# Second layer norm moved from the FFN group phase into the attention steps: Vector normalises into a full-size buffer, GpSimd computes the inverse deviation, ScalarE stages each group for the transposes

A Trainium2 kernel in raw Bass, reviewed for correctness before it was run.

## The reference

~~~python
import numpy as np
import jax
import jax.numpy as jnp
def _softmax(x, axis=-1):
    return jax.nn.softmax(x, axis=axis)
def _gelu(x):
    return jax.nn.gelu(x, approximate=True)
def _silu(x):
    return jax.nn.silu(x)
def _sigmoid(x):
    return jax.nn.sigmoid(x)
def _layernorm(x, axis=-1, eps=1e-05):
    m = jnp.mean(x, axis=axis, keepdims=True)
    v = jnp.var(x, axis=axis, keepdims=True)
    return (x - m) / jnp.sqrt(v + eps)
def _scatter_add(tgt, idx, src, axis=0):
    return tgt.at[idx].add(src)
def _segment_sum(src, seg, n):
    return jax.ops.segment_sum(src, seg, n)
kernel_name = 'mk_xattn_ffn_d1_seqx_r8_b8fdf1'
def setup_inputs(seed: int=0):
    np.random.seed(seed)
    _w = jnp.asarray
    def _rec_inputs():
        import jax
        import jax.numpy as jnp
        _rk = jax.random.key(seed)
        x = -0.0002928 + 1 * jax.random.normal(jax.random.fold_in(_rk, 1), (64, 64, 128), jnp.float32)
        _lenS = 64 - jax.random.randint(jax.random.fold_in(_rk, 7), (64,), 0, max(1, 64 // 4) + 1, jnp.int32)
        _lenS2 = 64 - jax.random.randint(jax.random.fold_in(_rk, 8), (64,), 0, max(1, 64 // 4) + 1, jnp.int32)
        _ctx_1024P = jax.random.normal(jax.random.fold_in(_rk, 11), (64, 16, 128), jnp.float32)
        _ctx_1024c = jax.random.dirichlet(jax.random.fold_in(_rk, 511), 0.3 * jnp.ones((16,), jnp.float32), (64, 64))
        _ctx_1024t = jnp.einsum('bsk,bkd->bsd', _ctx_1024c, _ctx_1024P)
        _ctx_1024t = _ctx_1024t * jax.lax.rsqrt(jnp.mean(jnp.square(_ctx_1024t)) + 1e-12) * 0.953939
        ctx_1024 = -1.39393e-06 + 0.999914 * (_ctx_1024t + 0.3 * jax.random.normal(jax.random.fold_in(_rk, 611), (64, 64, 128), jnp.float32))
        return (x, ctx_1024)
    x, ctx_1024 = _rec_inputs()
    def _L0_xattn_setup():
        import jax, jax.numpy as jnp
        import numpy as np
        DIM = 128
        H = 16
        DH = DIM // H
        EPS = 1.1920928955078125e-07
        def _rms_norm(t, gamma):
            var = jnp.mean(jnp.square(t), axis=-1, keepdims=True)
            return t * jax.lax.rsqrt(var + EPS) * gamma
        key = jax.random.key(seed)
        ks = jax.random.split(key, 6)
        b, n, m = (2, 256, 256)
        x = jax.random.normal(ks[0], (b, n, DIM), dtype=jnp.float32)
        c = jax.random.normal(ks[1], (b, m, DIM), dtype=jnp.float32)
        Wq = jax.random.normal(ks[2], (DIM, DIM), dtype=jnp.float32) * 0.02
        bq = jnp.zeros((DIM,), dtype=jnp.float32)
        Wkv = jax.random.normal(ks[3], (2 * DIM, DIM), dtype=jnp.float32) * 0.02
        bkv = jnp.zeros((2 * DIM,), dtype=jnp.float32)
        q_gamma = jnp.ones((DH,), dtype=jnp.float32)
        k_gamma = jnp.ones((DH,), dtype=jnp.float32)
        return {'x': x, 'c': c, 'Wq': Wq, 'bq': bq, 'Wkv': Wkv, 'bkv': bkv, 'q_gamma': q_gamma, 'k_gamma': k_gamma}
    _L0_xattn_all = _L0_xattn_setup()
    _L0_xattn_in = {k: v for k, v in _L0_xattn_all.items() if k in ('Wq', 'bq', 'Wkv', 'bkv', 'q_gamma', 'k_gamma')}
    del _L0_xattn_all
    def _L0_ffn_setup():
        import jax, jax.numpy as jnp
        import numpy as np
        MANT_BITS = 8
        _PWL_X = jnp.linspace(-4.0, 4.0, 33, dtype=jnp.float32)
        _PWL_Y = 0.5 * _PWL_X * (1.0 + jax.lax.erf(_PWL_X / jnp.sqrt(jnp.float32(2.0))))
        def float2fix(x, mantissa_bits):
            s = jnp.float32(2.0 ** mantissa_bits)
            q = jnp.round(x * s) / s
            return x + jax.lax.stop_gradient(q - x)
        def pwlin_gelu_basic(x, mantissa_bits_in, mantissa_bits_out):
            xq = float2fix(x, mantissa_bits_in)
            y = jnp.interp(xq, _PWL_X, _PWL_Y)
            y = jnp.where(xq > 4.0, xq, jnp.where(xq < -4.0, jnp.float32(0.0), y))
            return float2fix(y, mantissa_bits_out)
        key = jax.random.key(seed)
        k_x, k_w1, k_b1, k_w2, k_b2 = jax.random.split(key, 5)
        dim, ff_dim = (128, 512)
        B, S = (32, 64)
        sc1 = 1.0 / np.sqrt(dim)
        sc2 = 1.0 / np.sqrt(ff_dim)
        return {'x': jax.random.normal(k_x, (B, S, dim), dtype=jnp.float32), 'w1': jax.random.uniform(k_w1, (dim, ff_dim), jnp.float32, -sc1, sc1), 'b1': jax.random.uniform(k_b1, (ff_dim,), jnp.float32, -sc1, sc1), 'w2': jax.random.uniform(k_w2, (ff_dim, dim), jnp.float32, -sc2, sc2), 'b2': jax.random.uniform(k_b2, (dim,), jnp.float32, -sc2, sc2)}
    _L0_ffn_all = _L0_ffn_setup()
    _L0_ffn_in = {k: v for k, v in _L0_ffn_all.items() if k in ('w1', 'b1', 'w2', 'b2')}
    del _L0_ffn_all
    return {'x': x, 'ctx_1024': ctx_1024, 'L0_xattn_Wq': _L0_xattn_in['Wq'], 'L0_xattn_bq': _L0_xattn_in['bq'], 'L0_xattn_Wkv': _L0_xattn_in['Wkv'], 'L0_xattn_bkv': _L0_xattn_in['bkv'], 'L0_xattn_q_gamma': _L0_xattn_in['q_gamma'], 'L0_xattn_k_gamma': _L0_xattn_in['k_gamma'], 'L0_ffn_w1': _L0_ffn_in['w1'], 'L0_ffn_b1': _L0_ffn_in['b1'], 'L0_ffn_w2': _L0_ffn_in['w2'], 'L0_ffn_b2': _L0_ffn_in['b2']}
def reference(x, ctx_1024, L0_xattn_Wq, L0_xattn_bq, L0_xattn_Wkv, L0_xattn_bkv, L0_xattn_q_gamma, L0_xattn_k_gamma, L0_ffn_w1, L0_ffn_b1, L0_ffn_w2, L0_ffn_b2):
    import jax
    import jax.numpy as jnp
    def _L0_xattn_ref(x, c, Wq, bq, Wkv, bkv, q_gamma, k_gamma):
        import jax, jax.numpy as jnp
        import numpy as np
        DIM = 128
        H = 16
        DH = DIM // H
        EPS = 1.1920928955078125e-07
        def _rms_norm(t, gamma):
            var = jnp.mean(jnp.square(t), axis=-1, keepdims=True)
            return t * jax.lax.rsqrt(var + EPS) * gamma
        b, n, _ = x.shape
        m = c.shape[1]
        q = x @ Wq.T + bq
        q = q.reshape(b, n, H, DH).transpose(0, 2, 1, 3)
        kv = c @ Wkv.T + bkv
        kv = kv.reshape(b, m, H, DH, 2).transpose(0, 2, 1, 3, 4)
        k = kv[..., 0]
        v = kv[..., 1]
        q = _rms_norm(q, q_gamma)
        k = _rms_norm(k, k_gamma)
        scale = 1.0 / jnp.sqrt(jnp.asarray(DH, dtype=q.dtype))
        scores = jnp.einsum('bhnd,bhmd->bhnm', q, k) * scale
        attn = jax.nn.softmax(scores, axis=-1)
        out = jnp.einsum('bhnm,bhmd->bhnd', attn, v)
        out = out.transpose(0, 2, 1, 3).reshape(b, n, H * DH)
        return out
    def _L0_ffn_ref(x, w1, b1, w2, b2):
        import jax, jax.numpy as jnp
        import numpy as np
        MANT_BITS = 8
        _PWL_X = jnp.linspace(-4.0, 4.0, 33, dtype=jnp.float32)
        _PWL_Y = 0.5 * _PWL_X * (1.0 + jax.lax.erf(_PWL_X / jnp.sqrt(jnp.float32(2.0))))
        def float2fix(x, mantissa_bits):
            s = jnp.float32(2.0 ** mantissa_bits)
            q = jnp.round(x * s) / s
            return x + jax.lax.stop_gradient(q - x)
        def pwlin_gelu_basic(x, mantissa_bits_in, mantissa_bits_out):
            xq = float2fix(x, mantissa_bits_in)
            y = jnp.interp(xq, _PWL_X, _PWL_Y)
            y = jnp.where(xq > 4.0, xq, jnp.where(xq < -4.0, jnp.float32(0.0), y))
            return float2fix(y, mantissa_bits_out)
        h = jnp.einsum('bsd,df->bsf', x, w1) + b1
        h = float2fix(h, MANT_BITS)
        h = pwlin_gelu_basic(h, MANT_BITS, MANT_BITS)
        h = float2fix(h, MANT_BITS)
        out = jnp.einsum('bsf,fd->bsd', h, w2) + b2
        return float2fix(out, MANT_BITS)
    x = x + _L0_xattn_ref(_layernorm(x, axis=-1), ctx_1024, L0_xattn_Wq, L0_xattn_bq, L0_xattn_Wkv, L0_xattn_bkv, L0_xattn_q_gamma, L0_xattn_k_gamma)
    x = x + _L0_ffn_ref(_layernorm(x, axis=-1), L0_ffn_w1, L0_ffn_b1, L0_ffn_w2, L0_ffn_b2)
    return x
_drawn_inputs = setup_inputs
def setup_inputs(seed=0):
    import zlib
    import numpy as np
    out = dict(_drawn_inputs(seed))
    spreads = {'L0_xattn_bq': (0.0, 0.387),
     'L0_xattn_bkv': (0.0, 0.1),
     'L0_xattn_q_gamma': (1.0, 0.6),
     'L0_xattn_k_gamma': (1.0, 0.6)}
    factors = {'L0_ffn_b1': 3.306}
    for name, (base, spread) in spreads.items():
        noise = np.random.default_rng([zlib.crc32(name.encode()), seed]).standard_normal(out[name].shape)
        drawn = base * np.exp(spread * noise) if base else spread * noise
        out[name] = jnp.asarray(drawn.astype(out[name].dtype))
    for name, factor in factors.items():
        out[name] = (out[name] * factor).astype(out[name].dtype)
    return out
~~~

## The kernel before

This version passed the check below.

Parts that the change does not touch are left out, as marked.

~~~python
from contextlib import ExitStack
import numpy as np
import concourse.bass as bass
from concourse import mybir
F32 = mybir.dt.float32
F16 = mybir.dt.float16
I32 = mybir.dt.int32
ALU = mybir.AluOpType
ACT = mybir.ActivationFunctionType
AX = mybir.AxisListType
P = 128
BATCH, SEQ, DIM = 64, 64, 128
TOKENS = BATCH * SEQ
HEADS, DH = 16, 8
FF = 512
TILES = TOKENS // P
STEPS = TILES // 2
PAIRS = HEADS // 2
ROWS = 32
KT = HEADS * ROWS // P
VW = 16
GT = 4
GROUPS = TILES // GT
GTOK = GT * P
CH = FF // P
UNITS = 2
UW = CH // UNITS * GTOK
SAFE_SCORE = 60.0
LOWEST_SHIFT = -60000.0
LN_EPS = 1e-5
RMS_EPS = 1.1920928955078125e-07
FIX = 256.0
ROUND = 12582912.0
SEG = 64
def xattn_ffn(nc, x_d, ctx_d, wq_d, bq_d, wkv_d, bkv_d, gq_d, gk_d, w1_d, b1_d, w2_d, b2_d, out_d):
# ... lines 36 to 42 left out
    ctx = ExitStack()
    with ctx:
        def sb(name, shape, dt=F32):
            return ctx.enter_context(nc.sbuf_tensor(name, shape, dt))
        def ps(name, shape, dt=F32):
            return ctx.enter_context(nc.psum_tensor(name, shape, dt))
        ident = sb("ident", [P, P])
        ident16 = sb("ident16", [P, P], F16)
        ones16 = sb("ones16", [P, P], F16)
        ln_eps = sb("ln_eps", [P, GT])
        minus_half = sb("minus_half", [P, GT])
        minus_one = sb("minus_one", [P, GT])
        rms_eps = sb("rms_eps", [P, 1])
        round_c = sb("round_c", [P, 1])
        round_out = sb("round_out", [P, 1])
        gelu_lo = sb("gelu_lo", [P, 1])
        gelu_hi = sb("gelu_hi", [P, 1])
        wq_raw = sb("wq_raw", [P, DIM])
        wkv_raw = sb("wkv_raw", [P, 2, DIM])
        wqT = sb("wqT", [P, DIM])
        wkT = sb("wkT", [P, HEADS, DH])
# ... lines 64 to 71 left out
        B_Q, B_K, B_1, B_2, B_END = 0, DIM, 2 * DIM, 2 * DIM + FF, 3 * DIM + FF
        b_rows = sb("b_rows", [3, B_END])
        b_rest = sb("b_rest", [3, B_END])
        b_hi = sb("b_hi", [3, B_END], F16)
        b_mid = sb("b_mid", [3, B_END], F16)
        b_pick = sb("b_pick", [3, B_END])
        b_parts = sb("b_parts", [P, B_END], F16)
        x_all = sb("x_all", [P, TOKENS])
        c_in = [sb(f"c_in{k}", [P, 2, DIM]) for k in range(2)]
        stats = sb("stats", [P, GT, 6])
        moments = sb("moments", [P, GT, 2])
        var_eps = sb("var_eps", [P, GT])
        rstd = sb("rstd", [P, GT])
        minus_mean = sb("minus_mean", [P, GT])
        shift = sb("shift", [P, GT])
        xn = sb("xn", [P, 2, DIM])
        xcT = sb("xcT", [P, 2, 2, P])
        qk_sq = sb("qk_sq", [P, 2, 2, DIM])
        ms = sb("ms", [P, 4 * HEADS])
        ms_ln = sb("ms_ln", [P, 4 * HEADS])
        rms_inv = sb("rms_inv", [P, 4 * HEADS])
        qk_hat = sb("qk_hat", [P, 2, 2, DIM])
        parts = sb("parts", [P, 2, 2, HEADS, 4, DH], F16)
        partsT = [sb(f"partsT{t}", [P, 2, KT, P], F16) for t in range(2)]
# ... lines 96 to 124 left out
            return banks_s[i // 2][:, 512 * (i % 2):512 * (i % 2 + 1)]
        names = """wqkv_loaded small_loaded ffw_loaded identity_set identity_ready consts_set consts_ready
            b_zeroed v_zeroed parts_zeroed blocks_set w_transposed w_ready setup_dve gqk_ready bqk_ready ffn_ready
            x_loaded c_loaded c_free ln_stats ln_moments ln_var ln_rstd xn_centred xn_ready
            in_t in_t_copied qk_proj qk_squared ms_ready ms_logged rms_ready qk_normed q_scaled
            hi_ready hi2_ready lo_ready parts_t parts_t_copied0 parts_t_copied1 scores_ready probs_ready v_proj v_evac
            pv_done outT_copied out_back den_ready attn_ready x1_ready
            bound_sq_ready g_done g_loaded g_stats g_moments g_var g_rstd g_centred g_xn g_in_t g_in_copied
            g_qk g_squared g_ms g_logged g_rms g_normed g_scaled g_high g_parts_t g_parts_copied g_scores g_max
            f_stats f_moments f_var f_neg f_rstd f_shift xn2_ready x2_t x2_t_copied h_proj hz_ready
            seg_ready frac_ready glo_ready ghi_ready rise_ready slope0_done slope1_done gelu0_done gelu1_done actq0_ready actq1_ready
            actq0_used ff_proj ffr_ready y_ready y_stored""".split()
        S = {n: ctx.enter_context(nc.semaphore(n)) for n in names}
        def wait(eng, name, value):
            if not isinstance(value, int) or value > 0:
                eng.wait_ge(S[name], value)
        def wait_alone(eng, name, value):
            wait(eng, name, value)
            if not isinstance(value, int):
                eng.nop(nofuse=True)
        block = ctx.enter_context(nc.Block())
        SAFE_BITS = int(np.float32((SAFE_SCORE / DH) ** 2).view(np.int32))
        def guarded(eng, tile_stages):
            eng.wait_ge(S["bound_sq_ready"], 1)
            bits = eng.value_load(bound_sq[0:1, 0:1].bitcast(I32))
            with eng.If(bits > SAFE_BITS):
                with eng.Fori(0, TILES) as t:
                    tile_stages(t)
                eng.wait_ge(S["g_done"], TILES + 1)
        def tok(step_or_group, tile, tiles_per):
            return bass.ds((step_or_group * tiles_per + tile) * P, P)
        LOOP_FROM, LOOP_TO = 2, STEPS - 4
        F_FROM, F_TO = 2, GROUPS - 3
        @block.sync
        def _(sp):
            def load_x(s):
                wait(sp, "x_loaded", s * 16)
                sp.dma_start(x_all[:, bass.ds(s * 2 * P, 2 * P)].rearrange("p (t d) -> p t d", t=2),
                             x_tok[:, bass.ds(s * 2, 2), :]).then_inc(S["x_loaded"], 16)
            def load_c(s, par):
                wait(sp, "c_loaded", s * 16)
                wait(sp, "c_free", s * 16 if not isinstance(s, int) or s > 1 else 0)
                sp.dma_start(c_in[par][:], c_tok[:, bass.ds(s * 2, 2), :]).then_inc(S["c_loaded"], 16)
            load_x(0)
            load_c(0, 0)
# ... lines 170 to 189 left out
            with sp.Fori(0, GROUPS) as g:
                sp.wait_ge(S["y_ready"], g + 1)
                sp.dma_start(out_tok[:, bass.ds(g * GT, GT), :], y_out[:].rearrange("p (t d) -> p t d", t=GT)).then_inc(S["y_stored"], 16)
            sp.wait_ge(S["y_stored"], 16 * GROUPS)
        @block.gpsimd
        def _(pool):
            g = nc.gpsimd
            g.memset(ident[:], 0.0).then_inc(S["identity_set"], 1)
            pool.wait_ge(S["identity_set"], 1)
            g.affine_select(out=ident[:], in_=ident[:], compare_op=ALU.not_equal, fill=1.0, base=0,
                            pattern=[[-1, P]], channel_multiplier=1).then_inc(S["identity_ready"], 1)
            g.memset(ln_eps[:], LN_EPS).then_inc(S["consts_set"], 1)
            g.memset(minus_half[:], -0.5).then_inc(S["consts_set"], 1)
            g.memset(minus_one[:], -1.0).then_inc(S["consts_set"], 1)
            pool.wait_ge(S["consts_set"], 3)
            def layer_norm(out, x, n, sems, count):
                var_done, rstd_done, centred, done = (S[name] for name in sems)
                g.tensor_tensor(var_eps[:, 0:n], moments[:, 0:n, 1], ln_eps[:, 0:n], ALU.add).then_inc(var_done, 1)
                g.tensor_tensor(out, x.rearrange("p (t d) -> p t d", t=n),
                                moments[:, 0:n, 0:1].to_broadcast([P, n, DIM]), ALU.subtract).then_inc(centred, 1)
                pool.wait_ge(var_done, count)
                g.tensor_tensor(rstd[:, 0:n], var_eps[:, 0:n], minus_half[:, 0:n], ALU.pow).then_inc(rstd_done, 1)
                pool.wait_ge(centred, count)
                pool.wait_ge(rstd_done, count)
                g.tensor_tensor(out, out, rstd[:, 0:n].unsqueeze(2).to_broadcast([P, n, DIM]), ALU.mult).then_inc(done, 1)
            def norm_x(s):
                wait(pool, "ln_moments", 2 * s + 2)
                wait(pool, "in_t", s)
                layer_norm(xn[:], x_all[:, bass.ds(s * 2 * P, 2 * P)], 2, ("ln_var", "ln_rstd", "xn_centred", "xn_ready"), s + 1)
            def scale_q(s):
                wait(pool, "qk_normed", s + 1)
                q = qk_hat[:, :, 0, :].rearrange("p t (h d) -> p t h d", d=DH)
                g.tensor_tensor(q, q, gqk[:, :].unsqueeze(1).unsqueeze(1).to_broadcast([P, 2, HEADS, DH]),
                                ALU.mult).then_inc(S["q_scaled"], 1)
            def lows(s):
                wait(pool, "hi_ready", s + 1)
                wait(pool, "parts_t", 2 * s)
                for which, slot in ((0, 1), (1, 2)):
                    g.tensor_tensor(parts[:, :, which, :, slot, :],
                                    qk_hat[:, :, which, :].rearrange("p t (h d) -> p t h d", d=DH),
                                    parts[:, :, which, :, 0, :], ALU.subtract).then_inc(S["lo_ready"], 1)
            def residual(s):
                wait(pool, "attn_ready", 2 * (s + 1))
                xs = x_all[:, bass.ds(s * 2 * P, 2 * P)]
                g.tensor_tensor(xs, xs, attn[:], ALU.add).then_inc(S["x1_ready"], 1)
            def step(s):
                if runs(s + 2, STEPS):
                    norm_x(s + 2)
                if runs(s + 1, STEPS):
                    scale_q(s + 1)
                    lows(s + 1)
                if runs(s - 1, STEPS):
                    residual(s - 1)
            g.tensor_copy(ident16[:], ident[:]).then_inc(S["consts_ready"], 1)
            g.memset(ones16[:], 1.0).then_inc(S["consts_ready"], 1)
            step(-2)
            g.memset(parts[:, :, :, :, :, :].rearrange("p t q h s d -> p (t q h s d)"), 0.0).then_inc(S["parts_zeroed"], 1)
            pool.wait_ge(S["parts_zeroed"], 1)
            for t in range(2):
                g.memset(parts[:, t, 1, :, 3, 0:1].rearrange("p h e -> p (h e)"), 1.0).then_inc(S["parts_zeroed"], 1)
            pool.wait_ge(S["v_zeroed"], 2)
            for k in range(2):
                for half in range(2):
                    wait(pool, "blocks_set", 2 * k + half)
                    g.memset(v_blk[k][64 * half:64 * half + 64, :, :, half, DH:DH + 1].rearrange("p b q e -> p b (q e)"), 1.0).then_inc(S["blocks_set"], 1)
            pool.wait_ge(S["blocks_set"], 4)
            pool.wait_ge(S["gqk_ready"], 1)
            def guard(t):
                pool.wait_ge(S["g_moments"], t + 1)
                layer_norm(xn_guard[:], x_guard[:], 1, ("g_var", "g_rstd", "g_centred", "g_xn"), t + 1)
            guarded(pool, guard)
            for s in range(-1, LOOP_FROM):
                step(s)
            with pool.Fori(LOOP_FROM // 2, LOOP_TO // 2) as j:
                step(2 * j)
                step(2 * j + 1)
            for s in range(LOOP_TO, STEPS - 1):
                step(s)
            def f_norm(gr):
                wait(pool, "f_moments", GT * (gr + 1))
                wait(pool, "xn2_ready", GT * gr)
                g.tensor_tensor(var_eps[:], moments[:, :, 1], ln_eps[:], ALU.add).then_inc(S["f_var"], 1)
                g.tensor_tensor(minus_mean[:], moments[:, :, 0], minus_one[:], ALU.mult).then_inc(S["f_neg"], 1)
                pool.wait_ge(S["f_var"], gr + 1)
                g.tensor_tensor(rstd[:], var_eps[:], minus_half[:], ALU.pow).then_inc(S["f_rstd"], 1)
                pool.wait_ge(S["f_neg"], gr + 1)
                pool.wait_ge(S["f_rstd"], gr + 1)
                g.tensor_tensor(shift[:], minus_mean[:], rstd[:], ALU.mult).then_inc(S["f_shift"], 1)
            def f_rise(gr, u):
                n = UNITS * gr + u
                wait(pool, "ghi_ready", n + 1)
                wait(pool, "glo_ready", n + 1)
                wait(pool, ("actq0_ready", "actq1_ready")[u], gr)
                g.tensor_tensor(rise[u][:], g_hi[u][:], g_lo[u][:], ALU.subtract).then_inc(S["rise_ready"], 1)
            def f_interpolate1(gr):
                wait(pool, "slope1_done", gr + 1)
                g.tensor_tensor(rise[1][:], g_lo[1][:], rise[1][:], ALU.add).then_inc(S["gelu1_done"], 1)
            def group(gr):
                if runs(gr, GROUPS):
                    f_rise(gr, 0)
                    f_rise(gr, 1)
                if runs(gr + 3, GROUPS):
                    f_norm(gr + 3)
                if runs(gr, GROUPS):
                    f_interpolate1(gr)
            group(-3)
            step(STEPS - 1)
            group(-2)
            group(-1)
            step(STEPS)
            for gr in range(0, F_FROM):
                group(gr)
            with pool.Fori(F_FROM, F_TO) as gr:
                group(gr)
            for gr in range(F_TO, GROUPS):
                group(gr)
        @block.scalar
        def _(act):
            a = nc.scalar
            for dst, src in ((wq_raw[:], wq_d), (wkv_raw[:], wkv_v)):
# ... lines 310 to 316 left out
            def copy_in(s):
                wait(act, "in_t", s + 1)
                wait(act, "v_proj", s)
                a.activation(xcT[:].rearrange("p a t n -> p (a t n)"), bank_in[:], ACT.Copy).then_inc(S["in_t_copied"], 1)
            def square(s):
                wait(act, "qk_proj", s + 1)
                wait(act, "ms_ready", s)
                a.activation(qk_sq[:].rearrange("p t q d -> p (t q d)"), bank_qk[:], ACT.Square).then_inc(S["qk_squared"], 1)
            def rms(s):
                wait(act, "ms_ready", s + 1)
                a.activation(ms_ln[:], ms[:], ACT.Ln, bias=rms_eps[:], scale=1.0 / DH).then_inc(S["ms_logged"], 1)
                wait(act, "ms_logged", s + 1)
                wait(act, "qk_normed", s)
                a.activation(rms_inv[:], ms_ln[:], ACT.Exp, scale=-0.5).then_inc(S["rms_ready"], 1)
            def copy_parts(s):
                wait(act, "parts_t", 2 * s + 1)
                wait(act, "scores_ready", 4 * s)
                a.activation(partsT[0][:].rearrange("p q k n -> p (q k n)"), bank_qkT[:], ACT.Copy).then_inc(S["parts_t_copied0"], 1)
            def copy_outT(s):
                wait(act, "pv_done", s + 1)
                wait(act, "out_back", s)
                a.activation(outT[:].rearrange("p t g n -> p (t g n)"), bank_o[:], ACT.Copy).then_inc(S["outT_copied"], 1)
            def exps(s, i):
                wait(act, "scores_ready", 4 * s + i + 1)
                wait(act, "pv_done", s)
                a.activation(probs[i][:].rearrange("p t g n -> p (t g n)"), bank_s(i), ACT.Exp).then_inc(S["probs_ready"], 1)
            def step(s):
                if runs(s + 1, STEPS):
                    square(s + 1)
# ... lines 346 to 360 left out
            def guard(t):
                act.wait_ge(S["g_in_t"], t + 1)
                a.activation(xcT[:, :, 0, :], bank_in[:, 0:2 * P].rearrange("p (a n) -> p a n", a=2), ACT.Copy).then_inc(S["g_in_copied"], 1)
                act.wait_ge(S["g_qk"], t + 1)
                a.activation(qk_sq[:, 0, :, :].rearrange("p q d -> p (q d)"), bank_qk[:, 0:2 * DIM], ACT.Square).then_inc(S["g_squared"], 1)
                act.wait_ge(S["g_ms"], t + 1)
                a.activation(ms_ln[:, 0:2 * HEADS], ms[:, 0:2 * HEADS], ACT.Ln, bias=rms_eps[:], scale=1.0 / DH).then_inc(S["g_logged"], 1)
                act.wait_ge(S["g_logged"], t + 1)
                a.activation(rms_inv[:, 0:2 * HEADS], ms_ln[:, 0:2 * HEADS], ACT.Exp, scale=-0.5).then_inc(S["g_rms"], 1)
                act.wait_ge(S["g_parts_t"], t + 1)
                a.activation(partsT[0][:].rearrange("p q k n -> p (q k n)"), bank_qkT[:], ACT.Copy).then_inc(S["g_parts_copied"], 1)
            guarded(act, guard)
            for s in range(-2, LOOP_FROM):
                step(s)
            with act.Fori(LOOP_FROM // 2, LOOP_TO // 2) as j:
                step(2 * j)
                step(2 * j + 1)
            for s in range(LOOP_TO, STEPS):
                step(s)
            def copy_x2(gr):
                wait(act, "x2_t", gr + 1)
                wait(act, "h_proj", UNITS * gr)
                a.activation(x2T[:], bank_in[:], ACT.Copy).then_inc(S["x2_t_copied"], 1)
            def norm_x2(gr):
                wait(act, "f_shift", gr + 1)
                wait(act, "x2_t", gr)
                for t in range(GT):
                    a.activation(xn2[:, t, :], x_all[:, tok(gr, t, GT)], ACT.Identity,
                                 bias=shift[:, t:t + 1], scale=rstd[:, t:t + 1]).then_inc(S["xn2_ready"], 1)
            def round_hidden(gr, u):
                n = UNITS * gr + u
                wait(act, "h_proj", n + 1)
                wait(act, "frac_ready", n - 1)
                a.activation(hz[u][:], banks_s[u][:], ACT.Identity, bias=round_c[:]).then_inc(S["hz_ready"], 1)
            def gelu(gr, u):
                n = UNITS * gr + u
                wait(act, "seg_ready", n + 1)
                wait(act, ("gelu0_done", "gelu1_done")[u], gr)
                wait(act, "rise_ready", n - 1)
                a.activation(g_lo[u][:], seg0[u][:], ACT.Gelu, bias=gelu_lo[:], scale=1.0 / FIX).then_inc(S["glo_ready"], 1)
                a.activation(g_hi[u][:], seg0[u][:], ACT.Gelu, bias=gelu_hi[:], scale=1.0 / FIX).then_inc(S["ghi_ready"], 1)
            def round_out_ff(gr):
                wait(act, "ff_proj", gr + 1)
                wait(act, "y_ready", gr)
                a.activation(ffr[:], bank_o[:], ACT.Identity, bias=round_out[:]).then_inc(S["ffr_ready"], 1)
            def group(gr):
                if runs(gr, GROUPS):
                    gelu(gr, 0)
                    gelu(gr, 1)
                if runs(gr + 2, GROUPS):
                    norm_x2(gr + 2)
                if runs(gr + 1, GROUPS):
                    round_hidden(gr + 1, 0)
                if runs(gr + 2, GROUPS):
                    copy_x2(gr + 2)
                if runs(gr + 1, GROUPS):
                    round_hidden(gr + 1, 1)
                if runs(gr - 1, GROUPS):
                    round_out_ff(gr - 1)
            group(-2)
# ... lines 421 to 429 left out
        def _(dve):
# ... lines 431 to 438 left out
            def ln_statistics(s):
                wait(dve, "x_loaded", (s + 1) * 16)
                for t in range(2):
                    v.bn_stats(stats[:, t, :], x_all[:, tok(s, t, 2)]).then_inc(S["ln_stats"], 1)
            def ln_aggregate(s):
                wait(dve, "xn_ready", s)
                wait_alone(dve, "ln_stats", 2 * s + 2)
                for t in range(2):
                    v.bn_aggr(moments[:, t, :], stats[:, t, :]).then_inc(S["ln_moments"], 1)
            def mean_square(s):
                wait(dve, "qk_squared", s + 1)
                wait(dve, "ms_logged", s)
                v.tensor_reduce(ms[:], qk_sq[:].rearrange("p t q (h d) -> p (t q h) d", d=DH), AX.X, ALU.add).then_inc(S["ms_ready"], 1)
            def normalise(s):
                wait(dve, "rms_ready", s + 1)
                wait(dve, "lo_ready", 2 * s)
                wait(dve, "hi2_ready", 3 * s)
                v.tensor_tensor(qk_hat[:].rearrange("p t q (h d) -> p (t q h) d", d=DH),
                                bank_qk[:].rearrange("p (e d) -> p e d", d=DH),
                                rms_inv[:].unsqueeze(2).to_broadcast([P, 4 * HEADS, DH]), ALU.mult).then_inc(S["qk_normed"], 1)
            def highs(s):
                if isinstance(s, int) and s == 0:
# ... lines 461 to 465 left out
                v.tensor_copy(parts[:, :, 0, :, 3, 0].rearrange("p t (k i) -> p t k i", i=4),
                              minus_max[:, bass.ds(s * 2 * HEADS, 2 * HEADS)].rearrange("p (t i k) -> p t k i", t=2, i=4)).then_inc(S["hi2_ready"], 1)
                for which, slot in ((0, 2), (1, 1)):
                    v.tensor_copy(parts[:, :, which, :, slot, :],
# ... lines 470 to 474 left out
            def bias_v(s, par):
                wait(dve, "v_proj", s + 1)
                wait(dve, "pv_done", s - 1)
                for half in range(2):
                    rows = slice(64 * half, 64 * half + 64)
                    v.tensor_tensor(v_blk[par][rows, :, :, half, 0:DH],
                                    bank_in[rows, 0:4 * 64].rearrange("p (b q d) -> p b q d", b=4, d=DH),
                                    bv_rep[rows, :, :, :].rearrange("p i g d -> p (i g) d").unsqueeze(1).to_broadcast([64, 4, PAIRS, DH]),
                                    ALU.add).then_inc(S["v_evac"], 1)
            def heads_out(s):
                wait(dve, "out_back", s + 1)
                wait(dve, "x1_ready", s)
                o = bank_o[:].rearrange("p (a i h e) -> p a i h e", i=4, h=2, e=VW)
                v.reciprocal(den_inv[:], bank_o[:].rearrange("p (c e) -> p c e", e=VW)[:, :, DH]).then_inc(S["den_ready"], 1)
                wait(dve, "den_ready", s + 1)
                for half in range(2):
                    v.tensor_tensor(attn[:].rearrange("p (a h i d) -> p a h i d", h=2, i=4, d=DH)[:, :, half],
                                    o[:, :, :, half, 0:DH],
                                    den_inv[:].rearrange("p (a i h) -> p a i h", i=4, h=2)[:, :, :, half].unsqueeze(3).to_broadcast([P, 4, 4, DH]),
                                    ALU.mult).then_inc(S["attn_ready"], 1)
            def step(s, par):
                if runs(s + 1, STEPS):
                    mean_square(s + 1)
                    normalise(s + 1)
                if runs(s, STEPS):
                    copy_parts(s)
                if runs(s + 1, STEPS):
                    bias_v(s + 1, 1 - par)
                    highs(s + 1)
                if runs(s - 1, STEPS):
                    heads_out(s - 1)
                if runs(s + 3, STEPS):
                    ln_statistics(s + 3)
                    ln_aggregate(s + 3)
            step(-3, 1)
            dve.wait_ge(S["w_transposed"], 1)
            v.tensor_copy(wqT[:], bank_qk[:, 0:DIM]).then_inc(S["w_ready"], 1)
            for gg in range(2):
                kvT = bank_qk[:, DIM + DIM * gg:2 * DIM + DIM * gg].rearrange("p (h d e) -> p h d e", d=DH, e=2)
# ... lines 514 to 523 left out
            def bias_parts(cols, ready):
# ... lines 525 to 530 left out
                v.scalar_tensor_tensor(b_parts[0:3, cols], b_rest[:, cols], ident[0:3, 2:3], b_pick[:, cols],
                                       ALU.mult, ALU.add).then_inc(S[ready], 1)
            dve.wait_ge(S["small_loaded"], 16 * 4)
            dve.wait_ge(S["identity_ready"], 1)
            dve.wait_ge(S["b_zeroed"], 1)
            kv = bkv_rep[:].rearrange("p (h d e) -> p h d e", d=DH, e=2)
            setup(v.tensor_tensor(gqk[:], gq_rep[:], gk_rep[:], ALU.mult))
            v.tensor_scalar(gqk[:], gqk[:], float(DH) ** -0.5, None, ALU.mult).then_inc(S["gqk_ready"], 1)
            dve.wait_ge(S["gqk_ready"], 1)
            setup(v.tensor_tensor(gqk_sq[:], gqk[:], gqk[:], ALU.mult))
# ... lines 541 to 548 left out
            def guard(t):
                dve.wait_ge(S["g_loaded"], 2 * 16 * t + 32)
                v.bn_stats(stats[:, 0, :], x_guard[:]).then_inc(S["g_stats"], 1)
                wait_alone(dve, "g_stats", t + 1)
                v.bn_aggr(moments[:, 0, :], stats[:, 0, :]).then_inc(S["g_moments"], 1)
                dve.wait_ge(S["g_squared"], t + 1)
                v.tensor_reduce(ms[:, 0:2 * HEADS], qk_sq[:, 0, :, :].rearrange("p q (h d) -> p (q h) d", d=DH), AX.X, ALU.add).then_inc(S["g_ms"], 1)
                dve.wait_ge(S["g_rms"], t + 1)
                hat = qk_hat[:, 0, :, :].rearrange("p q (h d) -> p (q h) d", d=DH)
                v.tensor_tensor(hat, bank_qk[:, 0:2 * DIM].rearrange("p (e d) -> p e d", d=DH),
                                rms_inv[:, 0:2 * HEADS].unsqueeze(2).to_broadcast([P, 2 * HEADS, DH]), ALU.mult).then_inc(S["g_normed"], 1)
                dve.wait_ge(S["g_normed"], t + 1)
                q = hat[:, 0:HEADS, :]
                v.tensor_tensor(q, q, gqk[:, :].unsqueeze(1).to_broadcast([P, HEADS, DH]), ALU.mult).then_inc(S["g_scaled"], 1)
                dve.wait_ge(S["g_scaled"], t + 1)
                v.tensor_copy(parts[:, 0, :, :, 0, :].rearrange("p q h d -> p (q h) d"), hat).then_inc(S["g_high"], 1)
# ... lines 565 to 570 left out
                v.tensor_scalar(minus_max[:, bass.ds(t * HEADS, HEADS)], row_max[:].rearrange("p i k -> p (i k)"),
                                -1.0, LOWEST_SHIFT, ALU.mult, ALU.max).then_inc(S["g_done"], 1)
            dve.wait_ge(S["xn_ready"], 1)
            dve.wait_ge(S["parts_zeroed"], 3)
            guarded(dve, guard)
            def ffn_weights():
                dve.wait_ge(S["ffw_loaded"], 16 * 4)
                v.tensor_scalar(w1[:], w1[:], FIX, None, ALU.mult).then_inc(S["ffn_ready"], 1)
                setup(v.tensor_scalar(b_rows[:, B_1:B_2], b_rows[:, B_1:B_2], FIX, None, ALU.mult))
                bias_parts(slice(B_1, B_END), "ffn_ready")
            for s in range(-2, LOOP_FROM):
                step(s, s % 2)
            with dve.Fori(LOOP_FROM // 2, LOOP_TO // 2) as j:
                step(2 * j, 0)
                step(2 * j + 1, 1)
            for s in range(LOOP_TO, STEPS - 1):
                step(s, s % 2)
            def f_statistics(gr):
                wait(dve, "f_moments", GT * gr)
                wait(dve, "x1_ready", GT // 2 * (gr + 1))
                for t in range(GT):
                    v.bn_stats(stats[:, t, :], x_all[:, tok(gr, t, GT)]).then_inc(S["f_stats"], 1)
            def f_aggregate(gr):
                wait(dve, "f_shift", gr)
                wait_alone(dve, "f_stats", GT * (gr + 1))
                for t in range(GT):
                    v.bn_aggr(moments[:, t, :], stats[:, t, :]).then_inc(S["f_moments"], 1)
            def f_segment(gr, u):
                n = UNITS * gr + u
                wait(dve, "hz_ready", n + 1)
                wait(dve, "ghi_ready", n - 1)
                v.tensor_scalar(seg0[u][:].bitcast(I32), hz[u][:].bitcast(I32), -SEG, None, ALU.bitwise_and).then_inc(S["seg_ready"], 1)
            def f_fraction(gr, u):
                wait(dve, f"slope{u}_done", gr)
                v.tensor_scalar(frac[u][:], hz[u][:].bitcast(I32), SEG - 1, None, ALU.bitwise_and).then_inc(S["frac_ready"], 1)
            def f_slope(gr, u):
                wait(dve, "rise_ready", UNITS * gr + u + 1)
                wait(dve, "frac_ready", UNITS * gr + u + 1)
                v.scalar_tensor_tensor(rise[u][:], rise[u][:], 1.0 / SEG, frac[u][:], ALU.mult, ALU.mult).then_inc(S[f"slope{u}_done"], 1)
            def f_interpolate0(gr):
                wait(dve, "slope0_done", gr + 1)
                v.tensor_tensor(rise[0][:], g_lo[0][:], rise[0][:], ALU.add).then_inc(S["gelu0_done"], 1)
            def f_round(gr, u):
                wait(dve, f"gelu{u}_done", gr + 1)
                wait(dve, ("actq0_used", "ff_proj")[u], gr)
                v.tensor_scalar(act_q[u][:].rearrange("p c n -> p (c n)"), rise[u][:], ROUND / FIX, ROUND / FIX, ALU.add, ALU.subtract).then_inc(S[f"actq{u}_ready"], 1)
            def f_out(gr):
                wait(dve, "ffr_ready", gr + 1)
                wait(dve, "y_stored", 16 * gr)
                v.scalar_tensor_tensor(y_out[:], ffr[:], ROUND / FIX, x_all[:, bass.ds(gr * GTOK, GTOK)],
                                       ALU.subtract, ALU.add).then_inc(S["y_ready"], 1)
            def group(gr):
                if runs(gr - 2, GROUPS):
                    f_out(gr - 2)
                if runs(gr + 3, GROUPS):
                    f_statistics(gr + 3)
                    f_aggregate(gr + 3)
                if runs(gr - 1, GROUPS):
                    f_round(gr - 1, 1)
                if runs(gr, GROUPS):
                    f_slope(gr, 0)
                    f_interpolate0(gr)
                if runs(gr + 1, GROUPS):
                    f_segment(gr + 1, 0)
                if runs(gr, GROUPS):
                    f_slope(gr, 1)
                if runs(gr + 1, GROUPS):
                    f_fraction(gr + 1, 0)
                if runs(gr, GROUPS):
                    f_round(gr, 0)
                if runs(gr + 1, GROUPS):
                    f_segment(gr + 1, 1)
                    f_fraction(gr + 1, 1)
            dve.wait_ge(S["xn_ready"], STEPS)
            group(-3)
            step(STEPS - 1, 1)
            group(-2)
            ffn_weights()
            group(-1)
            step(STEPS, 0)
            for gr in range(0, F_FROM):
                group(gr)
            with dve.Fori(F_FROM, F_TO) as gr:
                group(gr)
            for gr in range(F_TO, GROUPS + 2):
                group(gr)
        @block.tensor
        def _(pe):
            t_ = nc.tensor
            pe.wait_ge(S["wqkv_loaded"], 16 * 2)
# ... lines 661 to 664 left out
            last.then_inc(S["w_transposed"], 1)
            def bias(bank, b0, width, times):
                t_.matmul(bank.rearrange("p (t d) -> p t d", t=times), ones16[:],
                          b_parts[:, b0:b0 + width].unsqueeze(1).to_broadcast([P, times, width]), start=True, stop=False)
            def transpose_in(s, par):
# ... lines 670 to 673 left out
                last.then_inc(S["c_free"], 32 if isinstance(s, int) and s == 0 else 16)
                wait(pe, "xn_ready", s + 1)
                for t in range(2):
                    last = t_.transpose(bank_in[:, P * t:P * t + P], xn[:, t, :], ident[:])
# ... lines 678 to 796 left out
                    pe.wait_ge(S["parts_zeroed"], 3)
                    pe.wait_ge(S["blocks_set"], 4)
                step(s, s % 2)
            with pe.Fori(LOOP_FROM // 2, LOOP_TO // 2) as j:
                step(2 * j, 0)
                step(2 * j + 1, 1)
            for s in range(LOOP_TO, STEPS):
                step(s, s % 2)
            def transpose_x2(gr):
                wait(pe, "xn2_ready", GT * (gr + 1))
                wait(pe, "x2_t_copied", gr)
                for t in range(GT):
                    last = t_.transpose(bank_in[:, P * t:P * t + P], xn2[:, t, :], ident[:])
                last.then_inc(S["x2_t"], 1)
            def hidden(gr, u):
                n = UNITS * gr + u
                wait(pe, "x2_t_copied", gr + 1)
                wait(pe, "hz_ready", n - 1)
                for c in range(CH // UNITS):
                    f0 = P * (CH // UNITS * u + c)
                    out = banks_s[u][:, GTOK * c:GTOK * (c + 1)]
                    t_.matmul(out, b_parts[:, B_1 + f0:B_1 + f0 + P], ones_row[:], start=True, stop=False)
                    last = t_.matmul(out, w1[:, f0:f0 + P], x2T[:], start=False, stop=True)
                last.then_inc(S["h_proj"], 1)
            ones_row = ones16[:, 0:1].to_broadcast([P, GTOK])
            def down(gr, u):
# ... lines 823 to 832 left out
                last.then_inc(S[("actq0_used", "ff_proj")[u]], 1)
            def group(gr):
                if runs(gr + 1, GROUPS):
                    hidden(gr + 1, 0)
# ... lines 837 to 858 left out
_INS = ['x', 'ctx_1024', 'L0_xattn_Wq', 'L0_xattn_bq', 'L0_xattn_Wkv', 'L0_xattn_bkv', 'L0_xattn_q_gamma',
        'L0_xattn_k_gamma', 'L0_ffn_w1', 'L0_ffn_b1', 'L0_ffn_w2', 'L0_ffn_b2']
_OUTS = [((BATCH, SEQ, DIM), 'float32')]
def kernel(**inputs):
# ... lines 863 to 868 left out
    for name in _INS:
        a = _np.ascontiguousarray(inputs[name])
        arrays[f"in_{name}_dram"] = a
        args.append(nc.dram_tensor(f"in_{name}_dram", a.shape, _mybir.dt.from_np(a.dtype), kind="ExternalInput").ap())
    for i, (shape, dtype) in enumerate(_OUTS):
        dt = _mybir.dt.from_np(_np.dtype(dtype))
        args.append(nc.dram_tensor(f"out_{i}_dram", shape, dt, kind="ExternalOutput").ap())
# ... lines 876 to 879 left out
~~~

## The change

The second layer norm was computed per FFN group, on the critical path of the FFN phase. The change runs it two steps behind the attention pipeline: Vector takes statistics of the finished residual rows, GpSimd forms `rstd2` by `pow`, and Vector writes the normalised rows to `xn2_all`. ScalarE then only copies one group into `xn2` for the PE transposes. Because the FFN no longer looks three groups ahead, `F_TO` grows to `GROUPS - 2`, and the drain gains one extra step to finish the last pair of tiles.

~~~diff
--- before.py
+++ after.py
@@ -48,11 +48,10 @@
             return ctx.enter_context(nc.psum_tensor(name, shape, dt))
         ident = sb("ident", [P, P])
         ident16 = sb("ident16", [P, P], F16)
         ones16 = sb("ones16", [P, P], F16)
-        ln_eps = sb("ln_eps", [P, GT])
-        minus_half = sb("minus_half", [P, GT])
-        minus_one = sb("minus_one", [P, GT])
+        ln_eps = sb("ln_eps", [P, 2])
+        minus_half = sb("minus_half", [P, 2])
         rms_eps = sb("rms_eps", [P, 1])
         round_c = sb("round_c", [P, 1])
         round_out = sb("round_out", [P, 1])
         gelu_lo = sb("gelu_lo", [P, 1])
@@ -77,14 +76,17 @@
         b_pick = sb("b_pick", [3, B_END])
         b_parts = sb("b_parts", [P, B_END], F16)
         x_all = sb("x_all", [P, TOKENS])
         c_in = [sb(f"c_in{k}", [P, 2, DIM]) for k in range(2)]
-        stats = sb("stats", [P, GT, 6])
-        moments = sb("moments", [P, GT, 2])
-        var_eps = sb("var_eps", [P, GT])
-        rstd = sb("rstd", [P, GT])
-        minus_mean = sb("minus_mean", [P, GT])
-        shift = sb("shift", [P, GT])
+        stats = sb("stats", [P, 2, 6])
+        moments = sb("moments", [P, 2, 2])
+        var_eps = sb("var_eps", [P, 2])
+        rstd = sb("rstd", [P, 2])
+        stats2 = sb("stats2", [P, 2, 6])
+        moments2 = sb("moments2", [P, 2, 2])
+        var_eps2 = sb("var_eps2", [P, 2])
+        rstd2 = sb("rstd2", [P, 2])
+        xn2_all = sb("xn2_all", [P, TOKENS])
         xn = sb("xn", [P, 2, DIM])
         xcT = sb("xcT", [P, 2, 2, P])
         qk_sq = sb("qk_sq", [P, 2, 2, DIM])
         ms = sb("ms", [P, 4 * HEADS])
@@ -130,9 +132,9 @@
             hi_ready hi2_ready lo_ready parts_t parts_t_copied0 parts_t_copied1 scores_ready probs_ready v_proj v_evac
             pv_done outT_copied out_back den_ready attn_ready x1_ready
             bound_sq_ready g_done g_loaded g_stats g_moments g_var g_rstd g_centred g_xn g_in_t g_in_copied
             g_qk g_squared g_ms g_logged g_rms g_normed g_scaled g_high g_parts_t g_parts_copied g_scores g_max
-            f_stats f_moments f_var f_neg f_rstd f_shift xn2_ready x2_t x2_t_copied h_proj hz_ready
+            ln2_stats ln2_moments ln2_var ln2_rstd xn2_ready xn2_staged x2_t x2_t_copied h_proj hz_ready
             seg_ready frac_ready glo_ready ghi_ready rise_ready slope0_done slope1_done gelu0_done gelu1_done actq0_ready actq1_ready
             actq0_used ff_proj ffr_ready y_ready y_stored""".split()
         S = {n: ctx.enter_context(nc.semaphore(n)) for n in names}
         def wait(eng, name, value):
@@ -153,9 +155,9 @@
                 eng.wait_ge(S["g_done"], TILES + 1)
         def tok(step_or_group, tile, tiles_per):
             return bass.ds((step_or_group * tiles_per + tile) * P, P)
         LOOP_FROM, LOOP_TO = 2, STEPS - 4
-        F_FROM, F_TO = 2, GROUPS - 3
+        F_FROM, F_TO = 2, GROUPS - 2
         @block.sync
         def _(sp):
             def load_x(s):
                 wait(sp, "x_loaded", s * 16)
@@ -199,10 +201,9 @@
             g.affine_select(out=ident[:], in_=ident[:], compare_op=ALU.not_equal, fill=1.0, base=0,
                             pattern=[[-1, P]], channel_multiplier=1).then_inc(S["identity_ready"], 1)
             g.memset(ln_eps[:], LN_EPS).then_inc(S["consts_set"], 1)
             g.memset(minus_half[:], -0.5).then_inc(S["consts_set"], 1)
-            g.memset(minus_one[:], -1.0).then_inc(S["consts_set"], 1)
-            pool.wait_ge(S["consts_set"], 3)
+            pool.wait_ge(S["consts_set"], 2)
             def layer_norm(out, x, n, sems, count):
                 var_done, rstd_done, centred, done = (S[name] for name in sems)
                 g.tensor_tensor(var_eps[:, 0:n], moments[:, 0:n, 1], ln_eps[:, 0:n], ALU.add).then_inc(var_done, 1)
                 g.tensor_tensor(out, x.rearrange("p (t d) -> p t d", t=n),
@@ -215,8 +216,14 @@
             def norm_x(s):
                 wait(pool, "ln_moments", 2 * s + 2)
                 wait(pool, "in_t", s)
                 layer_norm(xn[:], x_all[:, bass.ds(s * 2 * P, 2 * P)], 2, ("ln_var", "ln_rstd", "xn_centred", "xn_ready"), s + 1)
+            def rstd_x2(s):
+                wait(pool, "ln2_moments", 2 * s + 2)
+                wait(pool, "xn2_ready", 2 * s)
+                g.tensor_tensor(var_eps2[:], moments2[:, :, 1], ln_eps[:], ALU.add).then_inc(S["ln2_var"], 1)
+                pool.wait_ge(S["ln2_var"], s + 1)
+                g.tensor_tensor(rstd2[:], var_eps2[:], minus_half[:], ALU.pow).then_inc(S["ln2_rstd"], 1)
             def scale_q(s):
                 wait(pool, "qk_normed", s + 1)
                 q = qk_hat[:, :, 0, :].rearrange("p t (h d) -> p t h d", d=DH)
                 g.tensor_tensor(q, q, gqk[:, :].unsqueeze(1).unsqueeze(1).to_broadcast([P, 2, HEADS, DH]),
@@ -234,8 +241,10 @@
                 g.tensor_tensor(xs, xs, attn[:], ALU.add).then_inc(S["x1_ready"], 1)
             def step(s):
                 if runs(s + 2, STEPS):
                     norm_x(s + 2)
+                if runs(s - 2, STEPS):
+                    rstd_x2(s - 2)
                 if runs(s + 1, STEPS):
                     scale_q(s + 1)
                     lows(s + 1)
                 if runs(s - 1, STEPS):
@@ -264,18 +273,8 @@
                 step(2 * j)
                 step(2 * j + 1)
             for s in range(LOOP_TO, STEPS - 1):
                 step(s)
-            def f_norm(gr):
-                wait(pool, "f_moments", GT * (gr + 1))
-                wait(pool, "xn2_ready", GT * gr)
-                g.tensor_tensor(var_eps[:], moments[:, :, 1], ln_eps[:], ALU.add).then_inc(S["f_var"], 1)
-                g.tensor_tensor(minus_mean[:], moments[:, :, 0], minus_one[:], ALU.mult).then_inc(S["f_neg"], 1)
-                pool.wait_ge(S["f_var"], gr + 1)
-                g.tensor_tensor(rstd[:], var_eps[:], minus_half[:], ALU.pow).then_inc(S["f_rstd"], 1)
-                pool.wait_ge(S["f_neg"], gr + 1)
-                pool.wait_ge(S["f_rstd"], gr + 1)
-                g.tensor_tensor(shift[:], minus_mean[:], rstd[:], ALU.mult).then_inc(S["f_shift"], 1)
             def f_rise(gr, u):
                 n = UNITS * gr + u
                 wait(pool, "ghi_ready", n + 1)
                 wait(pool, "glo_ready", n + 1)
@@ -287,17 +286,13 @@
             def group(gr):
                 if runs(gr, GROUPS):
                     f_rise(gr, 0)
                     f_rise(gr, 1)
-                if runs(gr + 3, GROUPS):
-                    f_norm(gr + 3)
                 if runs(gr, GROUPS):
                     f_interpolate1(gr)
-            group(-3)
             step(STEPS - 1)
-            group(-2)
-            group(-1)
             step(STEPS)
+            step(STEPS + 1)
             for gr in range(0, F_FROM):
                 group(gr)
             with pool.Fori(F_FROM, F_TO) as gr:
                 group(gr)
@@ -380,14 +375,12 @@
             def copy_x2(gr):
                 wait(act, "x2_t", gr + 1)
                 wait(act, "h_proj", UNITS * gr)
                 a.activation(x2T[:], bank_in[:], ACT.Copy).then_inc(S["x2_t_copied"], 1)
-            def norm_x2(gr):
-                wait(act, "f_shift", gr + 1)
+            def stage_x2(gr):
+                wait(act, "xn2_ready", GT * (gr + 1))
                 wait(act, "x2_t", gr)
-                for t in range(GT):
-                    a.activation(xn2[:, t, :], x_all[:, tok(gr, t, GT)], ACT.Identity,
-                                 bias=shift[:, t:t + 1], scale=rstd[:, t:t + 1]).then_inc(S["xn2_ready"], 1)
+                a.activation(xn2[:].rearrange("p t d -> p (t d)"), xn2_all[:, bass.ds(gr * GTOK, GTOK)], ACT.Copy).then_inc(S["xn2_staged"], 1)
             def round_hidden(gr, u):
                 n = UNITS * gr + u
                 wait(act, "h_proj", n + 1)
                 wait(act, "frac_ready", n - 1)
@@ -407,9 +400,9 @@
                 if runs(gr, GROUPS):
                     gelu(gr, 0)
                     gelu(gr, 1)
                 if runs(gr + 2, GROUPS):
-                    norm_x2(gr + 2)
+                    stage_x2(gr + 2)
                 if runs(gr + 1, GROUPS):
                     round_hidden(gr + 1, 0)
                 if runs(gr + 2, GROUPS):
                     copy_x2(gr + 2)
@@ -444,8 +437,23 @@
                 wait(dve, "xn_ready", s)
                 wait_alone(dve, "ln_stats", 2 * s + 2)
                 for t in range(2):
                     v.bn_aggr(moments[:, t, :], stats[:, t, :]).then_inc(S["ln_moments"], 1)
+            def ln2_statistics(s):
+                wait(dve, "x1_ready", s + 1)
+                wait(dve, "ln2_moments", 2 * s)
+                for t in range(2):
+                    v.bn_stats(stats2[:, t, :], x_all[:, tok(s, t, 2)]).then_inc(S["ln2_stats"], 1)
+                wait(dve, "xn2_ready", 2 * s)
+                wait_alone(dve, "ln2_stats", 2 * s + 2)
+                for t in range(2):
+                    v.bn_aggr(moments2[:, t, :], stats2[:, t, :]).then_inc(S["ln2_moments"], 1)
+            def norm_x2(s):
+                wait(dve, "ln2_moments", 2 * s + 2)
+                wait(dve, "ln2_rstd", s + 1)
+                for t in range(2):
+                    v.tensor_scalar(xn2_all[:, tok(s, t, 2)], x_all[:, tok(s, t, 2)], moments2[:, t, 0:1], rstd2[:, t:t + 1],
+                                    ALU.subtract, ALU.mult).then_inc(S["xn2_ready"], 1)
             def mean_square(s):
                 wait(dve, "qk_squared", s + 1)
                 wait(dve, "ms_logged", s)
                 v.tensor_reduce(ms[:], qk_sq[:].rearrange("p t q (h d) -> p (t q h) d", d=DH), AX.X, ALU.add).then_inc(S["ms_ready"], 1)
@@ -494,14 +502,19 @@
                                     ALU.mult).then_inc(S["attn_ready"], 1)
             def step(s, par):
                 if runs(s + 1, STEPS):
                     mean_square(s + 1)
+                if runs(s - 2, STEPS):
+                    ln2_statistics(s - 2)
+                if runs(s + 1, STEPS):
                     normalise(s + 1)
                 if runs(s, STEPS):
                     copy_parts(s)
                 if runs(s + 1, STEPS):
                     bias_v(s + 1, 1 - par)
                     highs(s + 1)
+                if runs(s - 2, STEPS):
+                    norm_x2(s - 2)
                 if runs(s - 1, STEPS):
                     heads_out(s - 1)
                 if runs(s + 3, STEPS):
                     ln_statistics(s + 3)
@@ -584,18 +597,8 @@
                 step(2 * j, 0)
                 step(2 * j + 1, 1)
             for s in range(LOOP_TO, STEPS - 1):
                 step(s, s % 2)
-            def f_statistics(gr):
-                wait(dve, "f_moments", GT * gr)
-                wait(dve, "x1_ready", GT // 2 * (gr + 1))
-                for t in range(GT):
-                    v.bn_stats(stats[:, t, :], x_all[:, tok(gr, t, GT)]).then_inc(S["f_stats"], 1)
-            def f_aggregate(gr):
-                wait(dve, "f_shift", gr)
-                wait_alone(dve, "f_stats", GT * (gr + 1))
-                for t in range(GT):
-                    v.bn_aggr(moments[:, t, :], stats[:, t, :]).then_inc(S["f_moments"], 1)
             def f_segment(gr, u):
                 n = UNITS * gr + u
                 wait(dve, "hz_ready", n + 1)
                 wait(dve, "ghi_ready", n - 1)
@@ -621,11 +624,8 @@
                                        ALU.subtract, ALU.add).then_inc(S["y_ready"], 1)
             def group(gr):
                 if runs(gr - 2, GROUPS):
                     f_out(gr - 2)
-                if runs(gr + 3, GROUPS):
-                    f_statistics(gr + 3)
-                    f_aggregate(gr + 3)
                 if runs(gr - 1, GROUPS):
                     f_round(gr - 1, 1)
                 if runs(gr, GROUPS):
                     f_slope(gr, 0)
@@ -640,16 +640,15 @@
                     f_round(gr, 0)
                 if runs(gr + 1, GROUPS):
                     f_segment(gr + 1, 1)
                     f_fraction(gr + 1, 1)
-            dve.wait_ge(S["xn_ready"], STEPS)
-            group(-3)
             step(STEPS - 1, 1)
-            group(-2)
             ffn_weights()
             group(-1)
             step(STEPS, 0)
-            for gr in range(0, F_FROM):
+            group(0)
+            step(STEPS + 1, 1)
+            for gr in range(1, F_FROM):
                 group(gr)
             with dve.Fori(F_FROM, F_TO) as gr:
                 group(gr)
             for gr in range(F_TO, GROUPS + 2):
@@ -802,9 +801,9 @@
                 step(2 * j + 1, 1)
             for s in range(LOOP_TO, STEPS):
                 step(s, s % 2)
             def transpose_x2(gr):
-                wait(pe, "xn2_ready", GT * (gr + 1))
+                wait(pe, "xn2_staged", gr + 1)
                 wait(pe, "x2_t_copied", gr)
                 for t in range(GT):
                     last = t_.transpose(bank_in[:, P * t:P * t + P], xn2[:, t, :], ident[:])
                 last.then_inc(S["x2_t"], 1)
~~~

## The check

The check is the build for the chip, then a run in the instruction-level simulator with its race detector on. The run must end, and the outputs must be finite and agree with the reference within bounds. The ways it can end:

A. it passes
B. a data race: two accesses to the same memory (SBUF, PSUM or DRAM) that nothing orders, a PSUM bank conflict among them
C. a semaphore race: a wait that different increments can meet, or an increment or clear that is not ordered with a wait and can change what the wait sees
D. deadlock or hang: instructions wait on each other for ever, whether the build finds the cycle, the simulator stops, or the run times out
E. NaN or inf turns up in an output or on the way
F. wrong values: finite, but they differ from the reference by more than the check allows
G. a read of memory that was never written or still holds another tile's data, or an access out of bounds
H. the build refuses the kernel: no space, an operand or instruction that the hardware rules do not allow, or a check of the builder such as low-precision accumulation
I. the chip stops the program with an error

## The review, before the run

Constants: STEPS = 16, GROUPS = 8, UNITS = 2, GT = 4. `step(s)` now handles the second norm of step s-2, so step 15 needs `step(17)`.

**Buffers in the steady loop**
- `x_all`: `residual` on GpSimd writes it, and `ln2_statistics(s)` waits `x1_ready` at s+1. Nothing writes those columns later. Safe.
- `stats2`: rewritten only after `wait(dve, "ln2_moments", 2 * s)`, and `bn_aggr` waits `ln2_stats` at 2s+2. Safe.
- `moments2`: rewritten after `wait(dve, "xn2_ready", 2 * s)`. That count implies `norm_x2(s-1)` has read it. It also covers GpSimd's read, because `norm_x2` waits `ln2_rstd`, which follows `ln2_var`.
- `var_eps2` and `rstd2`: `rstd_x2(s)` waits `xn2_ready` at 2s, so the earlier readers are done.
- `xn2_all`: each column is written once. `stage_x2(gr)` waits 4(gr+1), which is two increments for each of two steps. Column ranges agree.
- `xn2`: rewritten after `x2_t` reaches gr; the transposes wait `xn2_staged` at gr+1. Safe.

**Steady-loop order**
- In DVE step s, `ln2_statistics(s-2)` needs `residual(s-2)` from GpSimd step s-1.
- GpSimd's `rstd_x2(s-2)` sits before `scale_q(s+1)` and needs moments that DVE issues earlier in the same step, and `xn2_ready` from DVE's step before.
- `norm_x2(s-2)` comes after both, so there is no cycle here.

**Bounds, space and arithmetic**
- The FFN loop now reaches gr = 5, and the largest visible lookahead is gr+2 = 7, in range.
- `xn2_all` adds 16 KiB per partition; the visible buffers leave ample room.
- Shrinking `stats`, `moments` and `rstd` to two tiles is consistent with n ≤ 2 in `layer_norm` and with the guard.
- Subtracting the mean and multiplying by `rstd2` is the right formula, with both pointer scalars F32.
- Five semaphores replace six.

**Drain order: the least trusted place**

GpSimd runs `step(STEPS - 1)`, `step(STEPS)`, `step(STEPS + 1)`, and only then `group(0)`. Vector runs `step(STEPS - 1, 1)`, `ffn_weights()`, `group(-1)`, `step(STEPS, 0)`, `group(0)`, and only then `step(STEPS + 1, 1)`. The two engines place `group(0)` and `step(17)` in opposite orders, so their waits need counting.

- GpSimd `step(17)` calls `rstd_x2(15)`, which waits `ln2_moments` ≥ 2·15+2 = 32.
- Through `step(16)`, Vector has run `ln2_statistics(0)` to `ln2_statistics(14)`, giving 30. Increments 31 and 32 come only from Vector's `step(17)`.
- Vector's `group(0)` comes first. Its first active call is `f_slope(0, 0)`, with `wait(dve, "rise_ready", UNITS * gr + u + 1)`, that is ≥ 1.
- `rise_ready` is incremented only by `f_rise`, which GpSimd first calls in `group(0)`, behind its blocked `step(17)`.

So Vector waits at `rise_ready` = 0 for GpSimd, and GpSimd waits at `ln2_moments` = 30 for Vector. Each engine's queue is in order, so neither can pass. No other engine increments either semaphore. The rest then starve: ScalarE stops in `gelu(1, 0)` on `seg_ready` ≥ 3, and Sync stops on `y_ready` ≥ 1. The old drain avoided this because both engines finished `step(STEPS)` before `group(0)`.

Calling `step(STEPS + 1, 1)` before `group(0)` on Vector would break the cycle. Alternatively, GpSimd could run `group(0)` before its `step(STEPS + 1)`.

**Could something trip earlier?**

The old `f_shift` chain also ordered the first `transpose_x2` write of `bank_in` after `bias_v(15)`. That link is gone. PE's step 15 still depends on `highs(15)`, which follows `bias_v(15)` on Vector, so a race report there is unlikely.

Chances: A 2%, B 3%, C 1%, D 91%, E 0.5%, F 1%, G 0.5%, H 1%, I 0%.

Forecast: D

## The result

The version deadlocked.

~~~text
DeadlockException: Deadlock detected!
simulate(): machine quiescent with 39 timeline(s) still parked — deadlock:
  core 0 I-1606: parked on SemWait { wait: SyncWait { sync_type: semaphore, id: 188, ant_name: Some("rise_ready"), wait_mode: sem_ge_imm, wait_value: Some(1), wait_reg: None }, receive_overhead_ns: 11 }
  core 0 I-3202: parked on DeviceAcquire { device: Engine { engine: PE, component: WAIT_STAGE }, role: OTHER, parts: DeviceParts { mask: 65535, mode: 0 } }
  core 0 I-3202: parked on SemWait { wait: SyncWait { sync_type: semaphore, id: 193, ant_name: Some("actq0_ready"), wait_mode: sem_ge_imm, wait_value: Some(1), wait_reg: None }, receive_overhead_ns: 29 }
  core 0 I-3203: parked on DeviceAcquire { device: Engine { engine: PE, component: WAIT_STAGE }, role: OTHER, parts: DeviceParts { mask: 65535, mode: 0 } }
  core 0 I-3204: parked on DeviceAcquire { device: Engine { engine: PE, component: WAIT_STAGE }, role: OTHER, parts: DeviceParts { mask: 65535, mode: 0 } }
  core 0 I-3205: parked on DeviceAcquire { device: Engine { engine: PE, component: WAIT_STAGE }, role: OTHER, parts: DeviceParts { mask: 65535, mode: 0 } }
  core 0 I-3206: parked on DeviceAcquire { device: Engine { engine: PE, component: WAIT_STAGE }, role: OTHER, parts: DeviceParts { mask: 65535, mode: 0 } }
  core 0 I-3207: parked on DeviceAcquire { device: Engine { engine: PE, component: WAIT_STAGE }, role: OTHER, parts: DeviceParts { mask: 65535, mode: 0 } }
  core 0 I-3208: parked on DeviceAcquire { device: Engine { engine: PE, component: WAIT_STAGE }, role: OTHER, parts: DeviceParts { mask: 65535, mode: 0 } }
  core 0 I-3209: parked on DeviceAcquire { device: Engine { engine: PE, component: WAIT_STAGE }, role: OTHER, parts: DeviceParts { mask: 65535, mode: 0 } }
  core 0 I-3382: parked on SemWait { wait: SyncWait { sync_type: semaphore, id: 198, ant_name: Some("y_ready"), wait_mode: sem_ge_reg, wait_value: None, wait_reg: Some("SP_tmp_170") }, receive_overhead_ns: 0 }
  core 0 I-469: parked on SemWait { wait: SyncWait { sync_type: semaphore, id: 175, ant_name: Some("ln2_moments"), wait_mode: sem_ge_imm, wait_value: Some(32), wait_reg: None }, receive_overhead_ns: 8 }
  core 0 I-878: parked on SemWait { wait: SyncWait { sync_type: semaphore, id: 184, ant_name: Some("seg_ready"), wait_mode: sem_ge_imm, wait_value: Some(3), wait_reg: None }, receive_overhead_ns: 4 }
  Core 0: DVE waits for PL, PL waits for DVE.
  The program has branches, so an instruction said to be still to come may never run.
[cut]
~~~

## The repair

A later version passed the same check. Against the failing version:

~~~diff
--- before.py
+++ after.py
@@ -285,20 +285,21 @@
                 g.tensor_tensor(rise[1][:], g_lo[1][:], rise[1][:], ALU.add).then_inc(S["gelu1_done"], 1)
             def group(gr):
                 if runs(gr, GROUPS):
                     f_rise(gr, 0)
                     f_rise(gr, 1)
                 if runs(gr, GROUPS):
                     f_interpolate1(gr)
             step(STEPS - 1)
             step(STEPS)
+            group(0)
             step(STEPS + 1)
-            for gr in range(0, F_FROM):
+            for gr in range(1, F_FROM):
                 group(gr)
             with pool.Fori(F_FROM, F_TO) as gr:
                 group(gr)
             for gr in range(F_TO, GROUPS):
                 group(gr)
         @block.scalar
         def _(act):
             a = nc.scalar
             for dst, src in ((wq_raw[:], wq_d), (wkv_raw[:], wkv_v)):
~~~

## Why

The fault is the order of two calls in the drain, on two engines.

GpSimd runs, after the change:
- `step(STEPS - 1)`
- `step(STEPS)`
- `step(STEPS + 1)`
- `for gr in range(0, F_FROM)`, whose first trip is `group(0)`

Vector runs:
- `step(STEPS - 1, 1)`, `ffn_weights()`, `group(-1)`
- `step(STEPS, 0)`
- `group(0)`
- `step(STEPS + 1, 1)`

With STEPS = 16 the extra step is `step(17)`. It comes before `group(0)` on GpSimd and after it on Vector.

**GpSimd's wait.** In its `step(17)` the active call is `rstd_x2(15)`. Its `wait(pool, "ln2_moments", 2 * s + 2)` asks for 32. Only Vector's `ln2_statistics` increments `ln2_moments`, twice per step. Through Vector's `step(16)` that makes `ln2_statistics(0)` to `ln2_statistics(14)`, or 30. The last two increments lie in Vector's `step(17)`.

**Vector's wait.** Its `group(0)` stands ahead of that step. The first active call there is `f_slope(0, 0)`, whose `wait(dve, "rise_ready", UNITS * gr + u + 1)` asks for 1. Only GpSimd's `f_rise` increments `rise_ready`, first in GpSimd's `group(0)`, which stands behind its parked `step(17)`. So Vector waits for GpSimd and GpSimd for Vector.

**The message agrees.** It parks one instruction on `rise_ready` with `wait_value: Some(1)` and one on `ln2_moments` with `Some(32)`, and adds "DVE waits for PL, PL waits for DVE." ScalarE's `gelu(1, 0)` also waits for `rise_ready` at 1, but only after `seg_ready`.

The other semaphore waits in the printed part of the message are starved by the cycle:
- `seg_ready` at 3 is `gelu(1, 0)`, n = 2. Vector's `group(-1)` gave two increments. The third is `f_segment(1, 0)`, which stands after `f_slope(0, 0)` in Vector's `group(0)`.
- PE's `actq0_ready` at 1 is met by `f_round(0, 0)`, later in the same Vector group.
- Sync's `y_ready` is first incremented by `f_out(0)` in Vector's `group(2)`.

**The repair.** It puts `group(0)` before `step(STEPS + 1)` on GpSimd and starts the following loop at 1, so group 0 is still run once. GpSimd's `group(0)` now needs `ghi_ready` and `glo_ready` from ScalarE, then `slope1_done` at 1 from `f_slope(0, 1)` in Vector's `group(0)`. Vector reaches that without its `step(17)`. Afterwards Vector enters `step(17)`, where `ln2_statistics(15)` needs `x1_ready` at 16. `residual(15)` in GpSimd's `step(16)` supplied it, so `ln2_moments` reaches 32 and `rstd_x2(15)` proceeds.

This removes the cycle and does not merely quiet the check. The diff holds nothing else, and the repaired version passed. The new buffers, the steady-loop waits, `xn2_staged` and the new `F_TO` are therefore not faults that this check can see.

Moving Vector's `step(STEPS + 1, 1)` ahead of its `group(0)` should also break the cycle by the same counts. That is not run. The evidence does not say which order is faster.

## On a chip

It would hang on a chip as well: each engine waits for an increment that stands later in the other engine's in-order stream, behind that engine's own wait. The Trainium skill's "Debugging Trainium Hangs" lists an unsatisfiable set of semaphore waits as a cause of kernel hangs, and an execute that outlives its timeout fails. The cycle itself rests on the code; no chip run is shown.

## The review in hindsight

The review was right, in the letter and in the cause. The step that decided it was to write out the two drains side by side and see that they "place `group(0)` and `step(17)` in opposite orders", then to count both semaphores: 30 against 32 for `ln2_moments`, and 0 against 1 for `rise_ready`. The awaited values, 32 and 1, are the ones the tool printed; it does not print the counts reached.

It also predicted ScalarE stopping in `gelu(1, 0)` on `seg_ready` at 3 and Sync on `y_ready`. It did not name PE's park on `actq0_ready`, which follows from the same cycle.

Of its two proposed cures, GpSimd running `group(0)` before `step(STEPS + 1)` is the repair that passed. The other, reordering Vector, was not run. Its steady-loop checks found no fault, which fits the repaired version passing with those lines unchanged.

## What to carry to other kernels

When a pipeline gets one step deeper, its drain gets one more call on each engine that runs the new deepest stage. Write out every engine's order of calls in the prologue and drain, and compare them wherever a wait in one engine's call is met by a call on another engine. For the last trip, count the increments that exist before each wait in the producer's own order. A steady loop whose waits are sound says nothing about a drain written out by hand.
